# A change to a kernel

A Trainium2 kernel in Tile. Each change is traced through the code before it is run; then its result is given, and at the end why.

## The inputs

From the reference program:

~~~python
kernel_name = 'mk_gnn_resnorm_d4_gnn_r16_9bc49c'
~~~

The reference program's inputs, by name, type and shape:

~~~text
x: float32 [3125, 128]
src: int32 [50000]
dst: int32 [50000]
edge_attr_128: float32 [50000, 128]
edge_weight: float32 [50000]
L0_gnn_W1: float32 [128, 128]
L0_gnn_b1: float32 [128]
L0_gnn_W2: float32 [128, 128]
L0_gnn_b2: float32 [128]
L0_gnn_W3: float32 [128, 128]
L0_gnn_b3: float32 [128]
L1_gnn_weight_l: float32 [128, 128]
L1_gnn_weight_r: float32 [128, 128]
L1_gnn_att: float32 [1, 4, 32]
L1_gnn_bias: float32 [128]
L2_gnn_W_f: float32 [384, 128]
L2_gnn_b_f: float32 [128]
L2_gnn_W_s: float32 [384, 128]
L2_gnn_b_s: float32 [128]
L3_gnn_conv_W: float32 [10, 128, 128]
L3_gnn_conv_b: float32 [10, 128]
L3_gnn_ln_g: float32 [10, 128]
L3_gnn_ln_b: float32 [10, 128]
L3_gnn_res_W: float32 [128, 128]
L3_gnn_res_b: float32 [128]
L3_gnn_res_g: float32 [128]
L3_gnn_res_beta: float32 [128]
~~~

## The kernel

This version passes the check below. Parts that the changes do not touch are left out, as marked.

~~~python
import math
from contextlib import ExitStack
import concourse.bass as bass
import concourse.tile as tile
from concourse import mybir
from concourse._compat import with_exitstack
from concourse.masks import make_identity
F32 = mybir.dt.float32
I32 = mybir.dt.int32
BF16 = mybir.dt.bfloat16
AF = mybir.ActivationFunctionType
OP = mybir.AluOpType
AX = mybir.AxisListType
PSUM = bass.MemoryType.PSUM
DRAM = bass.MemoryType.DRAM
P = 128
D = 128
KC = 4
G = KC * P
ROWS = 7
BW = 464
CK = 5
LATE = 6
SC = 14
BLOCKS = ((0, 4), (4, 4), (8, 3), (11, 3))
SE = SC * P
NEAR = 40
SPAN = SC + 2 * NEAR
HEADS, HD = 4, 32
# ... lines 30 to 37 left out
def tile_gnn_stack(ctx: ExitStack, tc: tile.TileContext, a: dict, out: bass.AP):
    nc = tc.nc
    N = out.shape[0]
# ... lines 41 to 48 left out
    const = ctx.enter_context(tc.tile_pool(name="const", bufs=1))
    keep = ctx.enter_context(tc.tile_pool(name="keep", bufs=1))
    dram = ctx.enter_context(tc.tile_pool(name="dram", bufs=1, space=DRAM))
# ... lines 52 to 59 left out
    iota_f = const.tile([P, P], F32, name="iota_f")
    nc.gpsimd.iota(iota_f, pattern=[[1, P]], base=0, channel_multiplier=0,
# ... lines 62 to 89 left out
        tc.add_manual_dep(ins.ins, before.ins.name, ORDER, reason="their order")
# ... lines 91 to 102 left out
    def after_writers(ins, table):
        for w in writers.get(table.name, ()):
            tc.add_manual_dep(ins.ins, w.ins.name, SYNC, reason="rows that it may have written")
        return ins
    def scatter(table, index, cols, values, add):
        group = []
        for j, c in enumerate(cols):
# ... lines 110 to 112 left out
            for w in group:
                tc.declare_no_dep(s.ins, w.ins, reason="other rows of the table")
# ... lines 115 to 128 left out
    NS = NCH // SC
# ... lines 130 to 132 left out
    iota_p = const.tile([P, 1], F32, name="iota_p")
    nc.gpsimd.iota(iota_p, pattern=[[0, 1]], base=0, channel_multiplier=1,
                   allow_small_or_imprecise_dtypes=True)
    def stretches():
        dst = a["dst_r"]
        with (
            tc.tile_pool(name="sorted", bufs=1) as one,
            tc.tile_pool(name="sorted_ps", bufs=1, space=PSUM) as ps,
        ):
# ... lines 142 to 163 left out
            nc.vector.tensor_tensor(scr, run[:, :NCH], run[:, NEAR:], op=OP.is_equal)
# ... lines 165 to 175 left out
    def build():
        with (
            tc.tile_pool(name="build1", bufs=1) as b1,
            tc.tile_pool(name="build2", bufs=2) as b2,
            tc.tile_pool(name="build3", bufs=4) as b3,
            tc.tile_pool(name="build_ps", bufs=1, space=PSUM) as bps,
        ):
# ... lines 183 to 202 left out
            for g in range(NG):
                c0 = g * KC
                drow, srow, wrow = edge_rows(b2, g, held, ("dst_r", "src_r", "ew_r"))
                krow = b2.tile([P, G], F32, name="krow")
                nc.vector.scalar_tensor_tensor(krow, srow, float(NP), drow, op0=OP.mult, op1=OP.add)
                total = b3.tile([P, KC], F32, name="total")
                before = b3.tile([P, KC], F32, name="before")
                for j in range(KC):
                    kc = key[:, c0 + j:c0 + j + 1]
                    n = (j + 1) * P
                    scr = b2.tile([P, G], F32, name="scr")
                    nc.vector.scalar_tensor_tensor(scr[:, :G - j * P], krow[:, j * P:], kc, wrow[:, j * P:],
                                                   op0=OP.is_equal, op1=OP.mult,
                                                   accum_out=total[:, j:j + 1])
                    scr = b2.tile([P, G], F32, name="scr")
                    nc.vector.scalar_tensor_tensor(scr[:, :n], krow[:, :n], kc, earlier[:, G - n:],
                                                   op0=OP.is_equal, op1=OP.mult,
                                                   accum_out=before[:, j:j + 1])
                    scr = b2.tile([P, G], F32, name="scr")
                    nc.vector.scalar_tensor_tensor(scr[:, :n], drow[:, :n], dst_f[:, c0 + j:c0 + j + 1],
                                                   earlier[:, G - n:], op0=OP.is_equal, op1=OP.mult,
                                                   accum_out=before_d[:, c0 + j:c0 + j + 1])
                sp = b3.tile([P, KC], F32, name="sp")
                nc.vector.scalar_tensor_tensor(sp, before, 0.5, key_d[:, c0:c0 + KC],
                                               op0=OP.is_gt, op1=OP.mult)
                at = b3.tile([P, KC], I32, name="at")
                nc.vector.tensor_add(at, sp, key[:, c0:c0 + KC])
                scatter(adj, at, range(KC), lambda j: total[:, j:j + 1], True)
                ohl = b2.tile([P, KC, P], F32, name="ohl")
                nc.vector.tensor_tensor(ohl, iota_f[:, None, :].to_broadcast([P, KC, P]),
                                        lo[:, c0:c0 + KC, None].to_broadcast([P, KC, P]), op=OP.is_equal)
                nc.vector.tensor_mul(ohl, ohl, ew_c[:, c0:c0 + KC, None].to_broadcast([P, KC, P]))
                ohh = b2.tile([P, KC, NT], F32, name="ohh")
                nc.vector.tensor_tensor(ohh, iota_f[:, None, :NT].to_broadcast([P, KC, NT]),
                                        hi[:, c0:c0 + KC, None].to_broadcast([P, KC, NT]), op=OP.is_equal)
# ... lines 238 to 252 left out
    def norm_factors(pool, u, name):
        mv = pool.tile([P, NT, 2], F32, name=name + "_mv")
        for t in range(NT):
            st = pool.tile([P, 6], F32, name=name + "_st", bufs=4)
            nc.vector.bn_stats(st, u[:, t, :])
            nc.vector.bn_aggr(mv[:, t, :], st)
# ... lines 259 to 270 left out
    def bc(v, n):
        return v[:, None, :].to_broadcast([P, n, v.shape[-1]])
    def scaled(to, of, t0, t1):
        nc.vector.tensor_mul(to[:, t0:t1, :], of[:, t0:t1, :],
                             dinv[:, t0:t1, None].to_broadcast([P, t1 - t0, D]))
# ... lines 276 to 285 left out
    class Convolutions:
# ... lines 287 to 303 left out
        def finish(self):
            if self.late:
                self.late()
                self.late = None
        def __call__(self, xs, w, done):
            for b in range(NBK):
                c0, c1 = b * BW, min(N, b * BW + BW)
                acc = self.ps.tile([P, 512], F32, name="acc", bufs=3)
                for t in range(NT):
# ... lines 313 to 316 left out
                    nc.tensor.matmul(acc[:, :c1 - c0], xs[:, t, :], k[:, t % CK, :c1 - c0],
                                     start=(t == 0), stop=(t == NT - 1))
                    if t == LATE:
                        self.finish()
                if b % 2:
                    nc.vector.tensor_copy(self.aggT[:, c0:c1], acc[:, :c1 - c0])
                else:
                    nc.scalar.activation(self.aggT[:, c0:c1], acc[:, :c1 - c0], AF.Copy)
                def late(t0=c0 // P, t1=NT if c1 == N else c1 // P):
# ... lines 326 to 331 left out
    def dinv_rows(t0, t1):
        return dinv[:, t0:t1, None].to_broadcast([P, t1 - t0, D])
    def times_dinv_plus(to, sums, bias, t0, t1):
        for t in range(t0, t1):
            nc.vector.scalar_tensor_tensor(to[:, t - t0, :], sums[:, t - t0, :], dinv[:, t:t + 1], bias,
                                           op0=OP.mult, op1=OP.add)
    def norm(rows, v, n):
        mv = rows.tile([P, 4, 2], F32, name="mv")
        for t in range(n):
            st = rows.tile([P, 6], F32, name="st", bufs=4)
            nc.vector.bn_stats(st, v[:, t, :])
            nc.vector.bn_aggr(mv[:, t, :], st)
        rs = rows.tile([P, 4], F32, name="rs")
# ... lines 345 to 352 left out
    def l0():
        with (
            tc.tile_pool(name="l0", bufs=1) as one,
            tc.tile_pool(name="l0_rows", bufs=3) as rows,
            tc.tile_pool(name="l0_adj", bufs=4) as stream,
            tc.tile_pool(name="l0_ps", bufs=1, space=PSUM) as ps,
        ):
# ... lines 360 to 368 left out
            for i in range(3):
                def done(sums, t0, t1, i=i):
                    v = rows.tile([P, 4, D], F32, name="v")[:, :t1 - t0, :]
# ... lines 372 to 375 left out
                    else:
                        nc.vector.scalar_tensor_tensor(v, v, 0.0, x[:, t0:t1, :], op0=OP.max, op1=OP.add)
                        mv, rs = norm(rows, v, t1 - t0)
                        subtract_scale(x[:, t0:t1, :], v, mv, rs, t1 - t0)
                conv(conv.xs[i % 2], ws[i], done)
            conv.finish()
    def l1():
        with (
            tc.tile_pool(name="l1", bufs=1) as one,
            tc.tile_pool(name="l1_rows", bufs=2) as two,
            tc.tile_pool(name="l1_ahead", bufs=3) as ahead,
        ):
# ... lines 388 to 393 left out
            nc.sync.dma_start(table[:NP, :].rearrange("(t p) d -> p t d", p=P),
                              empty[:, None, :].to_broadcast([P, NT, SW]))
# ... lines 396 to 399 left out
            bias = row_bcast(one, a["L1_gnn_bias"], D, "bias")
            with tc.tile_pool(name="l1_ps0", bufs=2, space=PSUM) as ps:
# ... lines 402 to 409 left out
            with (
                tc.tile_pool(name="l1_ps_e", bufs=1, space=PSUM) as ps_e,
                tc.tile_pool(name="l1_ps_s", bufs=2, space=PSUM) as ps_s,
            ):
                held = {}
                for g in range(NG):
                    c0 = g * KC
                    drow, = edge_rows(two, g, held, ("dst_r",))
                    z = ahead.tile([P, KC, D], F32, name="z")
                    xj = ahead.tile([P, KC, D], F32, name="xj")
                    for j in range(KC):
                        gather(z[:, j, :], left, dst_i, c0 + j)
                        gather(xj[:, j, :], right, src_i, c0 + j)
                    same = two.tile([P, KC, G], F32, name="same")
                    other = two.tile([P, KC, G], F32, name="other")
                    for j in range(KC):
                        nc.vector.tensor_scalar(same[:, j, :], drow, dst_f[:, c0 + j:c0 + j + 1], None,
                                                op0=OP.is_equal)
                        nc.scalar.activation(other[:, j, :], same[:, j, :], AF.Copy, bias=-BIG, scale=BIG)
                    nc.vector.tensor_add(z, z, xj)
# ... lines 430 to 435 left out
                    for h in range(HEADS):
                        for j in range(KC):
                            i = j * HEADS + h
                            nc.tensor.transpose(erow[:, h, j * P:(j + 1) * P],
                                                e[:, i:i + 1].to_broadcast([P, P]), ident)
# ... lines 441 to 452 left out
                    nc.vector.tensor_mul(msg[:, :, :HD], xj.rearrange("p k (h d) -> p (k h) d", d=HD),
                                         w[:, :, None].to_broadcast([P, KC * HEADS, HD]))
                    nc.vector.tensor_copy(msg[:, :, HD:], w[:, :, None])
                    sums = ps_s.tile([P, KC, 256], F32, name="sums")
# ... lines 457 to 462 left out
                    for j in range(KC):
                        gather(old[:, j, :], table, dst_i, c0 + j)
# ... lines 465 to 473 left out
                    nc.vector.tensor_mul(part, sums[:, :, :HEADS * HB].rearrange("p k (h d) -> p k h d", d=HB),
                                         f[:, 1, :, :, None].to_broadcast([P, KC, HEADS, HB]))
                    o4 = old[:, :, :HEADS * HB].rearrange("p k (h d) -> p k h d", d=HB)
                    nc.vector.tensor_mul(o4, o4, f[:, 0, :, :, None].to_broadcast([P, KC, HEADS, HB]))
                    nc.vector.tensor_add(new[:, :, :HEADS * HB], old[:, :, :HEADS * HB],
                                         part.rearrange("p k h d -> p k (h d)"))
                    scatter(table, dst_w, range(c0, c0 + KC), lambda j: new[:, j, :], False)
# ... lines 481 to 487 left out
            nc.vector.tensor_mul(u.rearrange("p t (h d) -> p t h d", d=HD), f4[:, :, :, :HD],
                                 den[:, :, :, None].to_broadcast([P, NT, HEADS, HD]))
            nc.vector.tensor_add(u, u, bc(bias, NT))
            nc.vector.tensor_add(u, u, x)
            layernorm_x(one, u)
    def l2():
        with (
            tc.tile_pool(name="l2", bufs=1) as one,
            tc.tile_pool(name="l2_rows", bufs=2) as two,
            tc.tile_pool(name="l2_ahead", bufs=3) as ahead,
        ):
# ... lines 499 to 503 left out
            nc.sync.dma_start(agg.rearrange("(t p) d -> p t d", p=P),
                              zero[:, None, :].to_broadcast([P, NT + KC, D]))
# ... lines 506 to 512 left out
            with tc.tile_pool(name="l2_ps0", bufs=2, space=PSUM) as ps:
# ... lines 514 to 522 left out
            with (
                tc.tile_pool(name="l2_ps_z", bufs=2, space=PSUM) as ps_z,
                tc.tile_pool(name="l2_ps_s", bufs=2, space=PSUM) as ps_s,
            ):
                held = {}
                eaT = None
                for g in range(NG):
                    c0 = g * KC
                    drow, = edge_rows(two, g, held, ("dst_r",))
                    if g % ROWS == 0:
                        n = min(ROWS, NG - g) * G
                        eaT = two.tile([D, ROWS * G], F32, name="eaT")
                        nc.sync.dma_start(eaT[:, :n], a["ea_t"][:, g * G:g * G + n])
                    e0 = (g % ROWS) * G
                    z = ahead.tile([P, KC, 2 * D], F32, name="z")
                    zj = ahead.tile([P, KC, 2 * D], F32, name="zj")
                    for j in range(KC):
                        gather(z[:, j, :], to_dst, dst_i, c0 + j)
                        gather(zj[:, j, :], to_src, src_i, c0 + j)
                    same = two.tile([P, KC, G], F32, name="same")
                    for j in range(KC):
                        nc.vector.tensor_scalar(same[:, j, :], drow, dst_f[:, c0 + j:c0 + j + 1], None,
                                                op0=OP.is_equal)
                    pz = ps_z.tile([P, KC, 2 * D], F32, name="pz")
                    for j in range(KC):
                        nc.tensor.matmul(pz[:, j, :], eaT[:, e0 + j * P:e0 + (j + 1) * P],
                                         w2[:, 2].rearrange("k s d -> k (s d)"), start=True, stop=True)
                    nc.vector.tensor_add(z, z, zj)
                    nc.vector.tensor_add(z, z, pz)
                    gate = two.tile([P, KC, D], F32, name="gate")
                    nc.scalar.activation(gate, z[:, :, :D], AF.Sigmoid)
                    core = two.tile([P, KC, D], F32, name="core")
                    nc.scalar.activation(core, z[:, :, D:], AF.Abs)
                    nc.scalar.activation(core, core, AF.Exp, scale=-1.0)
                    nc.scalar.activation(core, core, AF.Ln, bias=1.0)
                    nc.vector.scalar_tensor_tensor(core, z[:, :, D:], 0.0, core, op0=OP.max, op1=OP.add)
                    msg = two.tile([P, KC, D], F32, name="msg")
                    nc.vector.tensor_mul(msg, gate, core)
                    sums = ps_s.tile([P, KC, D], F32, name="sums")
# ... lines 562 to 565 left out
                    add = ahead.tile([P, KC, D], F32, name="add")
                    nc.vector.tensor_copy(add, sums)
                    scatter(agg, dst_w, range(c0, c0 + KC), lambda j: add[:, j, :], True)
# ... lines 569 to 572 left out
    def moments(pool, t, ve, ac, eps):
        st = pool.tile([P, 6], F32, name="st")
        ve.bn_stats(st, t["u"])
        t["mv"] = mv = pool.tile([P, 2], F32, name="mv")
        ve.bn_aggr(mv, st)
        t["rs"] = rs = pool.tile([P, 3], F32, name="rs")
        ac.activation(rs[:, 1:2], mv[:, 1:2], AF.Ln, bias=eps)
        ac.activation(rs[:, 0:1], rs[:, 1:2], AF.Exp, scale=-0.5)
# ... lines 581 to 598 left out
    def window_shifts(pool):
        apart = pool.tile([P, P], F32, name="apart")
        nc.vector.tensor_scalar(apart, iota_f, iota_p, -1.0, op0=OP.subtract, op1=OP.mult)
# ... lines 602 to 605 left out
    def l1_sorted():
        with (
            tc.tile_pool(name="s1", bufs=1) as one,
            tc.tile_pool(name="s1_rows", bufs=2) as two,
            tc.tile_pool(name="s1_ahead", bufs=3) as ahead,
        ):
# ... lines 612 to 649 left out
            nc.vector.tensor_tensor(dl.rearrange("p (s c) -> p s c", c=SC), order,
                                    first_f[:, :NS, None].to_broadcast([P, NS, SC]), op=OP.subtract)
# ... lines 652 to 660 left out
            bias = row_bcast(one, a["L1_gnn_bias"], D, "bias")
            eps = one.tile([P, 1], F32, name="eps")
            nc.vector.memset(eps, EPS)
            apart, step = window_shifts(one)
            with tc.tile_pool(name="s1_ps0", bufs=2, space=PSUM) as ps:
                for q in range(0, NCH, P):
                    n = min(P, NCH - q)
                    pl = ps.tile([P, P], F32, name="pl")
                    nc.tensor.transpose(pl[:n, :], dl[:, q:q + n], ident)
                    lrow = two.tile([P, P], BF16, name="lrow")
                    nc.vector.tensor_copy(lrow[:n, :], pl[:n, :])
                    nc.sync.dma_start(local[q:q + n, :], lrow[:n, :])
                xT = transposed_x(one, ps)
                for t in range(NT):
                    pp = ps.tile([P, 2 * D], F32, name="pp")
                    nc.tensor.matmul(pp, xT[:, t * P:(t + 1) * P], wlr, start=True, stop=True)
                    h = two.tile([P, 2 * D], F32, name="h")
                    nc.vector.tensor_copy(h, pp)
                    parts = two.tile([P, 3, D], BF16, name="parts")
                    evict = three_parts(parts, h[:, :D])
                    nc.sync.dma_start(left[t * P:(t + 1) * P], parts)
                    nc.sync.dma_start(right[t * P:(t + 1) * P, :], h[:, D:])
# ... lines 683 to 694 stand in the diff
                    t["first"] = first_of(s)
                    t["hl"] = two.tile([P, 3, D], BF16, name="hl")
                    sp.dma_start(t["hl"], left[bass.ds(t["first"], P)])
# ... lines 698 to 704 stand in the diff
                def select(s):
                    t = st[s]
                    t["of_node"] = two.tile([P, SE], BF16, name="of_node")
# ... lines 708 to 714 stand in the diff
                    for c in range(n):
                        pe_.matmul(zT[:, c * P:(c + 1) * P], t["xj"][:, c0 + c, :], ident,
                                   start=False, stop=(c == n - 1))
                    t["leaky", b] = leaky = ahead.tile([D, 4 * P], F32, name="leaky")
                    ac.activation(leaky[:, :n * P], zT[:, :n * P], AF.Copy, scale=SLOPE)
# ... lines 720 to 726 stand in the diff
                    for c in range(n):
                        i = (c0 + c) * HEADS
                        pe_.matmul(t["pe"][:, i:i + HEADS], leaky[:, c * P:(c + 1) * P], att,
                                   start=True, stop=True)
                def keep_logits(s):
                    t = st[s]
                    t["e"] = e = ahead.tile([P, HEADS, SC], F32, name="e", bufs=4)
                    ve.tensor_copy(e, t["pe"].rearrange("p (c h) -> p h c", h=HEADS))
                    sp.dma_start(logits[:, NEAR + s * SE:NEAR + (s + 1) * SE].rearrange(
                        "h (p c) -> p h c", c=SC), e)
                def neighbours(s):
                    t = st[s]
                    t["xw"] = two.tile([P, D], F32, name="xw")
                    sp.dma_start(t["xw"], before[bass.ds(t["first"], P)])
                    t["near"] = two.tile([P, HEADS, SPAN], F32, name="near")
                    sp.dma_start(t["near"], bass.AP(
                        tensor=logits.tensor, offset=logits.offset + s * SE,
                        ap=[[SC, P], [2 * NEAR + NCH * P, HEADS], [1, SPAN]]))
                def place(s, b):
                    t, (c0, n) = st[s], BLOCKS[b]
# ... lines 747 to 753 stand in the diff
                    up = two.tile([P, HEADS, NEAR + SC], F32, name="up")
                    down = two.tile([P, HEADS, NEAR + SC], F32, name="down")
                    for h in range(HEADS):
                        ve.tensor_tensor_scan(up[:, h, :], fresh[:, s, :NEAR + SC],
                                              t["near"][:, h, :NEAR + SC], -BIG, op0=OP.add, op1=OP.max)
                        ve.tensor_tensor_scan(
                            down[:, h, ::-1], fresh[:, s, NEAR + 1:SPAN + 1][:, ::-1],
                            t["near"][:, h, NEAR:][:, ::-1], -BIG, op0=OP.add, op1=OP.max)
# ... lines 762 to 768 stand in the diff
                    if b == 0:
                        t["msg"] = two.tile([P, SC * HEADS, HB], F32, name="msg")
                    msg = t["msg"][:, c0 * HEADS:(c0 + n) * HEADS, :]
                    wf = t["w"][:, c0:c0 + n, :].rearrange("p c h -> p (c h)")[:, :, None]
                    ve.tensor_mul(msg[:, :, :HD],
                                  t["xj"][:, c0:c0 + n, :].rearrange("p c (h d) -> p (c h) d", d=HD),
                                  wf.to_broadcast([P, n * HEADS, HD]))
                    ve.tensor_copy(msg[:, :, HD:], wf)
                def carry(s):
                    t = st[s]
                    if s:
                        t["shift"] = shift = two.tile([P, P], F32, name="shift")
                        ve.tensor_scalar(shift, apart, step[:, s:s + 1], None, op0=OP.is_equal)
                def add_up(s):
                    t = st[s]
                    t["sums"] = sums = ps_s.tile([P, HEADS * HB], F32, name="sums")
                    for c in range(SC):
                        pe_.matmul(sums, t["of_edge"][:, c, :], t["msg"][:, c * HEADS:(c + 1) * HEADS, :],
                                   start=(c == 0), stop=(s == 0 and c == SC - 1))
                    if s:
                        pe_.matmul(sums, t["shift"], st[s - 1]["agg"], start=False, stop=True)
                def rows(s):
                    t = st[s]
                    t["agg"] = agg = two.tile([P, HEADS * HB], F32, name="agg")
                    ve.tensor_copy(agg, t["sums"])
                    by_head = agg.rearrange("p (h d) -> p h d", d=HB)
                    den = two.tile([P, HEADS], F32, name="den")
                    ve.tensor_scalar_max(den, by_head[:, :, HD], 1e-16)
                    ve.reciprocal(den, den)
                    t["u"] = u = two.tile([P, D], F32, name="u")
                    ve.tensor_mul(u.rearrange("p (h d) -> p h d", d=HD), by_head[:, :, :HD],
                                  den[:, :, None].to_broadcast([P, HEADS, HD]))
                    ve.tensor_add(t["xw"], t["xw"], bias)
                    ve.tensor_add(u, u, t["xw"])
                    moments(two, t, ve, ac, eps)
# ... lines 804 to 846 stand in the diff
            tc.tile_pool(name="s2", bufs=1) as one,
            tc.tile_pool(name="s2_rows", bufs=2) as two,
            tc.tile_pool(name="s2_ahead", bufs=3) as ahead,
        ):
            to_dst = dram.tile([NP + P, 3, 2 * D], BF16, name="s2_to_dst")
            to_src = dram.tile([NP, 2 * D], F32, name="s2_to_src")
            before = dram.tile([NP + P, D], F32, name="s2_before")
            after = dram.tile([NP + P, D], F32, name="s2_after")
            local = dram.tile([NCH * P], BF16, name="s2_local")
            dl = one.tile([P, NCH], F32, name="dl")
            nc.vector.tensor_tensor(dl.rearrange("p (s c) -> p s c", c=SC),
                                    dst_f.rearrange("p (s c) -> p s c", c=SC),
                                    first_f[:, :NS, None].to_broadcast([P, NS, SC]), op=OP.subtract)
            order = one.tile([P, NS, SC], I32, name="order")
            v = a["dst_r"]
            nc.sync.dma_start(order, bass.AP(tensor=v.tensor, offset=v.offset,
                                             ap=[[SC, P], [SE, NS], [1, SC]]))
            lrow = one.tile([P, NS, SC], BF16, name="lrow")
            nc.vector.tensor_tensor(lrow, order, first_f[:, :NS, None].to_broadcast([P, NS, SC]),
# ... lines 866 to 877 left out
                nc.scalar.dma_start(w2[:, :, s, :], a[name].rearrange("(r k) d -> k r d", k=D))
            b2 = one.tile([P, 2, D], F32, name="b2")
            for s, name in enumerate(("L2_gnn_b_f", "L2_gnn_b_s")):
                v = a[name]
                nc.scalar.dma_start(b2[:, s, :], bass.AP(tensor=v.tensor, offset=v.offset, ap=[[0, P], [1, D]]))
            eps = one.tile([P, 1], F32, name="eps")
            nc.vector.memset(eps, EPS)
            apart, step = window_shifts(one)
            with tc.tile_pool(name="s2_ps0", bufs=2, space=PSUM) as ps:
                xT = transposed_x(one, ps)
                for t in range(NT):
                    pp = ps.tile([P, 2, 2, D], F32, name="pp")
                    nc.tensor.matmul(pp, xT[:, t * P:(t + 1) * P], w2[:, :2], start=True, stop=True)
                    h = two.tile([P, 2, 2, D], F32, name="h")
                    nc.vector.tensor_add(h[:, 0], pp[:, 0], b2)
                    nc.scalar.activation(h[:, 1], pp[:, 1], AF.Copy)
                    parts = two.tile([P, 3, 2, D], BF16, name="parts")
                    evict = three_parts(parts, h[:, 0])
                    nc.sync.dma_start(to_src[t * P:(t + 1) * P, :].rearrange("p (s d) -> p s d", d=D), h[:, 1])
# ... lines 897 to 908 stand in the diff
                    t = st[s]
                    t["first"] = first_of(s)
                    t["td"] = two.tile([P, 3, 2 * D], BF16, name="td")
                    sp.dma_start(t["td"], to_dst[bass.ds(t["first"], P)])
                    t["xw"] = two.tile([P, D], F32, name="xw")
                    sp.dma_start(t["xw"], before[bass.ds(t["first"], P)])
                    t["zj"] = ahead.tile([P, SC, 2 * D], F32, name="zj")
                    for j in range(SC):
                        gather(t["zj"][:, j, :], to_src, src_i, s * SC + j)
# ... lines 918 to 934 stand in the diff
                        pe_.matmul(pz[:, j, :], eaT[:, e], w2[:, 2].rearrange("k s d -> k (s d)"),
                                   start=True, stop=False)
                        for i in range(3):
                            pe_.matmul(pz[:, j, :], of_node[:, e], t["td"][:, i, :],
                                       start=False, stop=(i == 2))
# ... lines 940 to 975 stand in the diff
                        ve.tensor_scalar(shift, apart, step[:, s:s + 1], None, op0=OP.is_equal)
                def add_up(s):
                    t = st[s]
                    t["sums"] = sums = ps_s.tile([P, D], F32, name="sums")
                    for j in range(SC):
                        pe_.matmul(sums, t["of_edge"][:, j, :], t["msg"][:, j, :], start=(j == 0),
                                   stop=(s == 0 and j == SC - 1))
                    if s:
                        pe_.matmul(sums, t["shift"], st[s - 1]["agg"], start=False, stop=True)
                def rows(s):
                    t = st[s]
                    t["agg"] = agg = two.tile([P, D], F32, name="agg")
                    ve.tensor_copy(agg, t["sums"])
                    t["u"] = u = two.tile([P, D], F32, name="u")
                    ve.scalar_tensor_tensor(u, t["xw"], 2.0, agg, op0=OP.mult, op1=OP.add)
                    moments(two, t, ve, ac, eps)
                def finish(s):
                    sp.dma_start(after[bass.ds(st[s]["first"], P)], normalized(two, st[s], ve))
# ... lines 994 to 1026 stand in the diff
            tc.tile_pool(name="l3", bufs=1) as one,
            tc.tile_pool(name="l3_rows", bufs=2) as rows,
            tc.tile_pool(name="l3_adj", bufs=3) as stream,
            tc.tile_pool(name="l3_ps", bufs=1, space=PSUM) as ps,
        ):
            conv = Convolutions(one, stream, ps, 10)
            wc = one.tile([D, L3, D], F32, name="wc")
            nc.scalar.dma_start(wc, a["L3_gnn_conv_W"].rearrange("l k d -> k l d"))
            wr = one.tile([D, D], F32, name="wr")
            nc.scalar.dma_start(wr, a["L3_gnn_res_W"])
            def three_rows(names):
                t = rows.tile([P, 3, D], F32, name="three", bufs=3)
                for i, v in enumerate(names):
                    nc.sync.dma_start(t[:, i, :], bass.AP(tensor=v.tensor, offset=v.offset, ap=[[0, P], [1, D]]))
                return [t[:, i, :] for i in range(3)]
            def norm_gelu(v, gain, beta, n):
                mv, rs = norm(rows, v, n)
                subtract_scale(v, v, mv, rs, n)
                nc.vector.tensor_mul(v, v, bc(gain, n))
# ... lines 1046 to 1050 left out
            for b in range(NB):
# ... lines 1052 to 1055 left out
                xT = rows.tile([P, 4, P], F32, name="xT")
# ... lines 1057 to 1060 left out
                v = rows.tile([P, 4, D], F32, name="v")[:, :t1 - t0, :]
# ... lines 1062 to 1064 left out
            for i in range(L3):
                bias, gain, beta = three_rows([a[f"L3_gnn_{n}"][i] for n in ("conv_b", "ln_g", "ln_b")])
                def done(sums, t0, t1, i=i, bias=bias, gain=gain, beta=beta):
                    n = t1 - t0
                    v = rows.tile([P, 4, D], F32, name="v")[:, :n, :]
                    times_dinv_plus(v, sums, bias, t0, t1)
# ... lines 1071 to 1075 left out
                    mv, rs = norm(rows, v, n)
                    y = rows.tile([P, 4, D], F32, name="y")
# ... lines 1078 to 1082 left out
            conv.finish()
# ... lines 1084 to 1096 left out
def kernel(**inputs):
# ... lines 1098 to 1104 left out
    src, dst, ew, ea = (given.pop(k) for k in ("src", "dst", "edge_weight", "edge_attr_128"))
# ... lines 1106 to 1124 left out
~~~

## The check

Each version is built for the chip and then run in the instruction-level simulator with its race detector on. The run must end, and the outputs must be finite and agree with the reference within bounds. A version can fail by a data race, a semaphore race, a deadlock, NaN or inf, wrong values, a read of memory that it has not written, or a refusal by the build. The simulator fills memory that was never written with NaN and refuses most reads of bytes that still belong to an earlier tile. Tile gives a tile its slot at its first write; tiles of one tag take their slots in the order in which the code first writes them, while other ready work may be reordered; a deadlock over slots is found when the kernel is built. The race detector takes semaphore waits and drains, with what follows from them, as order. Queue order serves between TensorE's matmuls and transposes, except in the row-tile case below; on another engine it does not order a compute instruction's write after an earlier compute instruction's read, whatever the distance. It also counts as data races, when nothing orders them, two engines on one PSUM bank and 32-partition quadrant, reads included; two matmuls from different row tiles of one tiling mode into one bank and quadrant; and two Pool instructions in which different Q7 cores both read or both write the same 16 partitions, the cores being counted from each operand's start partition. A wait on an engine's compute instruction covers its earlier compute instructions. Most reads of SBUF or PSUM bytes last written under another tensor's name are refused, padding included.

## Change 1, to the kernel above

~~~diff
--- before.py
+++ after.py
@@ -683,12 +683,15 @@
             with (
                 tc.tile_pool(name="s1_ps_z", bufs=3, space=PSUM) as ps_z,
                 tc.tile_pool(name="s1_ps_e", bufs=2, space=PSUM) as ps_e,
-                tc.tile_pool(name="s1_ps_s", bufs=2, space=PSUM) as ps_s,
+                tc.tile_pool(name="s1_ps_s", bufs=1, space=PSUM) as ps_s,
+                tc.tile_pool(name="s1_ps_w", bufs=1, space=PSUM) as ps_w,
             ):
                 tables = nc.scalar.preload_act_table_set("natural_log_exp_and_others")
                 follow(tables, evict)
                 pe_, ve, ac, sp = map(InOrder, (nc.tensor, nc.vector, nc.scalar, nc.sync))
                 ac.last = tables
+                iota_ps = ps_w.tile([P, P], F32, name="iota_ps")
+                ve.tensor_copy(iota_ps, iota_f)
                 st = [{} for _ in range(NS)]
                 def load(s):
                     t = st[s]
@@ -698,7 +701,7 @@
                     t["drow"] = two.tile([P, SE], BF16, name="drow")
                     sp.dma_start(t["drow"], bass.AP(tensor=local.tensor, offset=local.offset + s * SE,
                                                     ap=[[0, P], [1, SE]]))
-                    t["xj"] = one.tile([P, SC, D], F32, name="xj", bufs=5)
+                    t["xj"] = one.tile([P, SC, D], F32, name="xj", bufs=6)
                     for c in range(SC):
                         gather(t["xj"][:, c, :], right, src_o, s * SC + c)
                     t["pe"] = ps_e.tile([P, SC * HEADS], F32, name="pe")
@@ -708,7 +711,7 @@
                     ve.tensor_scalar(t["of_node"], t["drow"], iota_p, None, op0=OP.is_equal)
                 def inputs(s, b):
                     t, (c0, n) = st[s], BLOCKS[b]
-                    t["zT"] = zT = ps_z.tile([D, 4 * P], F32, name="zT")
+                    t["zT", b] = zT = ps_z.tile([D, 4 * P], F32, name="zT")
                     for i in range(3):
                         pe_.matmul(zT[:, :n * P], t["hl"][:, i, :], t["of_node"][:, c0 * P:(c0 + n) * P],
                                    start=(i == 0), stop=False)
@@ -720,7 +723,7 @@
                 def positive(s, b):
                     t, n = st[s], BLOCKS[b][1]
                     leaky = t["leaky", b]
-                    ve.tensor_max(leaky[:, :n * P], t["zT"][:, :n * P], leaky[:, :n * P])
+                    ve.tensor_max(leaky[:, :n * P], t.pop(("zT", b))[:, :n * P], leaky[:, :n * P])
                 def logit(s, b):
                     t, (c0, n) = st[s], BLOCKS[b]
                     leaky = t.pop(("leaky", b))
@@ -747,7 +750,7 @@
                     if b == 0:
                         t["of_edge"] = two.tile([P, SC, P], F32, name="of_edge")
                     ve.tensor_tensor(
-                        t["of_edge"][:, c0:c0 + n, :], iota_f[:, None, :].to_broadcast([P, n, P]),
+                        t["of_edge"][:, c0:c0 + n, :], iota_ps[:, None, :].to_broadcast([P, n, P]),
                         dl[:, s * SC + c0:s * SC + c0 + n, None].to_broadcast([P, n, P]), op=OP.is_equal)
                 def weights(s):
                     t = st[s]
@@ -762,7 +765,7 @@
                     top = two.tile([P, HEADS, SC], F32, name="top")
                     ve.tensor_max(top, up[:, :, NEAR:], down[:, :, :SC])
                     ve.tensor_sub(top, t["e"], top)
-                    t["w"] = w = two.tile([P, SC, HEADS], F32, name="w")
+                    t["w"] = w = ps_w.tile([P, SC, HEADS], F32, name="w")
                     ac.activation(w.rearrange("p c h -> p h c"), top, AF.Exp)
                 def messages(s, b):
                     t, (c0, n) = st[s], BLOCKS[b]
@@ -804,43 +807,44 @@
                 def finish(s):
                     sp.dma_start(after[bass.ds(st[s]["first"], P)], normalized(two, st[s], ve))
                     st[s] = {"agg": st[s]["agg"]}
+                NK = len(BLOCKS)
                 load(0)
                 select(0)
                 for s in range(NS + 4):
-                    for b in range(len(BLOCKS)):
+                    for b in range(NK):
                         if b == 0 and s + 1 < NS:
                             load(s + 1)
                         if s < NS:
                             inputs(s, b)
-                        if b == 0 and 0 <= s - 1 < NS:
-                            logit(s - 1, len(BLOCKS) - 1)
-                            keep_logits(s - 1)
-                        if b and s < NS:
-                            logit(s, b - 1)
+                        r, q = divmod(s * NK + b - 2, NK)
+                        if 0 <= r < NS:
+                            logit(r, q)
                         if b == 0 and 0 <= s - 3 < NS:
-                            add_up(s - 3)
-                        if b == 1 and 0 <= s - 2 < NS:
-                            neighbours(s - 2)
-                        if b == 1 and 0 <= s - 3 < NS:
-                            rows(s - 3)
-                        if b == 2 and 0 <= s - 3 < NS:
-                            finish(s - 3)
-                        if b == 2 and 0 <= s - 2 < NS:
-                            weights(s - 2)
+                            for q in range(NK):
+                                messages(s - 3, q)
+                            carry(s - 3)
+                        if b == 1:
+                            if 0 <= s - 1 < NS:
+                                keep_logits(s - 1)
+                            if 0 <= s - 3 < NS:
+                                add_up(s - 3)
+                            if s + 1 < NS:
+                                select(s + 1)
+                            if 0 <= s - 2 < NS:
+                                for q in range(NK):
+                                    place(s - 2, q)
+                        if b == 2:
+                            if 0 <= s - 2 < NS:
+                                neighbours(s - 2)
+                            if 0 <= s - 3 < NS:
+                                rows(s - 3)
+                        if b == 3:
+                            if 0 <= s - 2 < NS:
+                                weights(s - 2)
+                            if 0 <= s - 3 < NS:
+                                finish(s - 3)
                         if s < NS:
                             positive(s, b)
-                        if b < 3 and 0 <= s - 2 < NS:
-                            place(s - 2, b)
-                        if b == 3 and 0 <= s - 2 < NS:
-                            messages(s - 2, 0)
-                            place(s - 2, 3)
-                            messages(s - 2, 1)
-                            carry(s - 2)
-                            messages(s - 2, 2)
-                        if b == 3 and s + 1 < NS:
-                            select(s + 1)
-                        if b == 3 and 0 <= s - 2 < NS:
-                            messages(s - 2, 3)
             nc.sync.dma_start(x, after[:NP].rearrange("(t p) d -> p t d", p=P))
     def l2_sorted():
         with (
@@ -897,12 +901,14 @@
                     nc.sync.dma_start(to_dst[t * P:(t + 1) * P].rearrange("p i (s d) -> p i s d", d=D), parts)
             with (
                 tc.tile_pool(name="s2_ps_z", bufs=3, space=PSUM) as ps_z,
-                tc.tile_pool(name="s2_ps_s", bufs=2, space=PSUM) as ps_s,
+                tc.tile_pool(name="s2_ps_s", bufs=1, space=PSUM) as ps_s,
             ):
                 tables = nc.scalar.preload_act_table_set("natural_log_exp_and_others")
                 follow(tables, evict)
                 pe_, ve, ac, sp = map(InOrder, (nc.tensor, nc.vector, nc.scalar, nc.sync))
                 ac.last = tables
+                iota_ps = ps_s.tile([P, P], F32, name="iota_ps")
+                ve.tensor_copy(iota_ps, iota_f)
                 st = [{} for _ in range(NS)]
                 NK = len(BLOCKS)
                 def load(s):
@@ -918,17 +924,19 @@
                 def load_block(s, b):
                     t, (j0, n) = st[s], BLOCKS[b]
                     e0 = s * SE + j0 * P
-                    t["eaT", b] = eaT = ahead.tile([D, 4 * P], F32, name="eaT", bufs=5)
+                    t["eaT", b] = eaT = ahead.tile([D, 4 * P], F32, name="eaT", bufs=6)
                     sp.dma_start(eaT[:, :n * P], a["ea_t"][:, e0:e0 + n * P])
-                    t["drow", b] = drow = ahead.tile([P, 4 * P], BF16, name="drow", bufs=5)
+                    t["drow", b] = drow = ahead.tile([P, 4 * P], BF16, name="drow", bufs=6)
                     sp.dma_start(drow[:, :n * P], bass.AP(
                         tensor=local.tensor, offset=local.offset + e0, ap=[[0, P], [1, n * P]]))
+                def select(s, b):
+                    t, n = st[s], BLOCKS[b][1]
+                    t["of_node", b] = of_node = ahead.tile([P, 4 * P], BF16, name="of_node", bufs=4)
+                    ve.tensor_scalar(of_node[:, :n * P], t.pop(("drow", b))[:, :n * P], iota_p, None,
+                                     op0=OP.is_equal)
                 def products(s, b):
                     t, n = st[s], BLOCKS[b][1]
-                    of_node = ahead.tile([P, 4 * P], BF16, name="of_node")
-                    ve.tensor_scalar(of_node[:, :n * P], t.pop(("drow", b))[:, :n * P], iota_p, None,
-                                     op0=OP.is_equal)
-                    eaT = t.pop(("eaT", b))
+                    of_node, eaT = t.pop(("of_node", b)), t.pop(("eaT", b))
                     t["pz", b] = pz = ps_z.tile([P, 4, 2 * D], F32, name="pz")
                     for j in range(n):
                         e = slice(j * P, (j + 1) * P)
@@ -940,36 +948,35 @@
                 def soften(s, b):
                     t, (j0, n) = st[s], BLOCKS[b]
                     t["z", b] = z = ahead.tile([P, 4, 2 * D], F32, name="z")
-                    ve.tensor_add(z[:, :n], t.pop(("pz", b))[:, :n], t["zj"][:, j0:j0 + n])
+                    ve.tensor_add(z[:, :n], t["pz", b][:, :n], t["zj"][:, j0:j0 + n])
                     t["soft", b] = soft = ahead.tile([P, 4, 2 * D], F32, name="soft")
                     ac.activation(soft[:, :n], z[:, :n], AF.Abs)
                 def soften_more(s, b):
                     n = BLOCKS[b][1]
-                    soft = st[s]["soft", b]
+                    soft = st[s].pop(("soft", b))
                     ac.activation(soft[:, :n], soft[:, :n], AF.Exp, scale=-1.0)
-                    ac.activation(soft[:, :n], soft[:, :n], AF.Ln, bias=1.0)
+                    ac.activation(st[s]["pz", b][:, :n], soft[:, :n], AF.Ln, bias=1.0)
                 def gate_core(s, b):
                     t, n = st[s], BLOCKS[b][1]
-                    z, soft = t.pop(("z", b)), t.pop(("soft", b))
+                    z, soft = t.pop(("z", b)), t["pz", b]
                     t["gate", b] = gate = ahead.tile([P, 4, D], F32, name="gate")
                     ve.scalar_tensor_tensor(gate[:, :n], z[:, :n, :D], 0.0, soft[:, :n, :D],
                                             op0=OP.min, op1=OP.subtract)
                     ac.activation(gate[:, :n], gate[:, :n], AF.Exp)
-                    t["core", b] = core = ahead.tile([P, 4, D], F32, name="core")
-                    ve.scalar_tensor_tensor(core[:, :n], z[:, :n, D:], 0.0, soft[:, :n, D:],
+                    ve.scalar_tensor_tensor(soft[:, :n, D:], z[:, :n, D:], 0.0, soft[:, :n, D:],
                                             op0=OP.max, op1=OP.add)
                 def messages(s, b):
                     t, (j0, n) = st[s], BLOCKS[b]
                     if b == 0:
                         t["msg"] = two.tile([P, SC, D], F32, name="msg")
                     ve.tensor_mul(t["msg"][:, j0:j0 + n], t.pop(("gate", b))[:, :n],
-                                  t.pop(("core", b))[:, :n])
+                                  t.pop(("pz", b))[:, :n, D:])
                 def place(s, b):
                     t, (j0, n) = st[s], BLOCKS[b]
                     if b == 0:
                         t["of_edge"] = two.tile([P, SC, P], F32, name="of_edge")
                     ve.tensor_tensor(
-                        t["of_edge"][:, j0:j0 + n, :], iota_f[:, None, :].to_broadcast([P, n, P]),
+                        t["of_edge"][:, j0:j0 + n, :], iota_ps[:, None, :].to_broadcast([P, n, P]),
                         dl[:, s * SC + j0:s * SC + j0 + n, None].to_broadcast([P, n, P]), op=OP.is_equal)
                     if b == 3 and s:
                         t["shift"] = shift = two.tile([P, P], F32, name="shift")
@@ -994,33 +1001,37 @@
                     st[s] = {"agg": st[s]["agg"]}
                 steps = [(s, b) for s in range(NS) for b in range(NK)]
                 load(0)
-                for k in range(3):
+                for k in range(4):
                     load_block(*steps[k])
+                for k in range(2):
+                    select(*steps[k])
                 products(0, 0)
                 for k in range(len(steps) + NK):
                     s, b = divmod(k, NK)
-                    if k + 3 < len(steps):
-                        load_block(*steps[k + 3])
+                    if k + 4 < len(steps):
+                        load_block(*steps[k + 4])
                     if b == 1 and s + 1 < NS:
                         load(s + 1)
                     if k + 1 < len(steps):
                         products(*steps[k + 1])
+                    if b == 1 and s:
+                        add_up(s - 1)
                     if k < len(steps):
                         soften(s, b)
                     if 0 <= k - 1 < len(steps):
                         gate_core(*steps[k - 1])
                     if k < len(steps):
                         soften_more(s, b)
+                    if k + 2 < len(steps):
+                        select(*steps[k + 2])
+                    if s < NS:
+                        place(s, b)
                     if 0 <= k - 1 < len(steps):
                         messages(*steps[k - 1])
-                    if b == 1 and s:
-                        add_up(s - 1)
                     if b == 2 and s:
                         rows(s - 1)
                     if b == 3 and s:
                         finish(s - 1)
-                    if s < NS:
-                        place(s, b)
             nc.sync.dma_start(x, after[:NP].rearrange("(t p) d -> p t d", p=P))
     def l3():
         with (
~~~

### Trace

1. The diff, in order.
 - l1 pools: `ps_s` goes to one buffer, and a new `ps_w` has one.
 - l1: `iota_ps` is a new PSUM [128,128] F32 tile, written by `ve.tensor_copy`.
 - l1: `xj` goes from 5 to 6 buffers. `zT` is keyed by block and popped in `positive`.
 - l1: `place` reads `iota_ps`. `w` moves from SBUF to `ps_w`.
 - l1 loop: logits lag two steps; messages, carry, place, select, keep_logits, neighbours, add_up, rows, weights and finish move.
 - l2: `ps_s` has one buffer and also holds `iota_ps`. `eaT` and `drow` have 6 buffers. `select` is split from `products`, with `of_node` at 4.
 - l2: the Ln result and the core go into `pz`; `core` disappears.
 - l2 loop: load lookahead 4, select lookahead 2; `add_up` and `place` come earlier.

2. PSUM room. In l1, `zT` is 512 F32, one bank, times 3. `pe` is 56 F32, padded to a bank, times 2. `sums`, `iota_ps` and `w` take one each: 3+2+1+1+1 = 8. In l2, `pz` is 4*256*4 = 4096 B, two banks, times 3 = 6; `sums` and `iota_ps` make 8. Both fill exactly the eight banks that the Trainium skill (PSUM page) gives.

3. SBUF room. l1 adds 14*128*4 = 7168 B and drops 2*224 B of `w`. l2 adds 2*2048 (`eaT`), 2*1024 (`drow`) and 1024 (`of_node`), and drops 3*2048 (`core`): +7168-6144 = +1024 B. The residents depend on NT and NCH, whose lines are left out, so no total can be formed.

4. Operand legality. `place` has `iota_ps` in PSUM and `dl` in SBUF. `messages` in l1 has `xj` in SBUF and `w` in PSUM; `gate_core` has `z` in SBUF and `pz` in PSUM; l2 `messages` has `gate` in SBUF and `pz` in PSUM. Each has one PSUM tensor input, the limit on the PSUM page of the Trainium skill. All PSUM writes by ScalarE and VectorE are F32, as that page demands. No Pool or DMA operand touches the new PSUM tiles: `keep_logits` sends `e`, an SBUF tile.

5. First writers. `iota_ps` is fully written before any `place`. `w` is written over all 14*4 entries by the Exp before `messages` reads it. `pz` for n=3 is written at `[:, :3]` by matmul, then by Ln at `[:, :3]`, and read only there. The name stays `pz`, so no read crosses names.

6. l1 logits. The first trip, s=0, b=0, gives divmod(-2,4) = (-1,2), skipped. At s=0, b=2 it gives (0,0). At s=1, b=0 and b=1 it gives (0,2) and (0,3), and `keep_logits(0)` follows at b=1. The last, (NS-1,3), comes at s=NS, b=1. At step m, `inputs(m)` needs a third `leaky` slot while m-1 and m-2 live; m-3 was read by `logit(m-3)` at step m-1. Three buffers suffice. `zT(m)` is popped within its own step.

7. Do neighbours read logits not yet written? `neighbours(s-2)` at b=2 reads 40 elements on each side of section s-2. The later side lies in section s-1, stored by `keep_logits(s-1)` at b=1 on the same `sp` wrapper, on the tracked DRAM tile. At s=NS+1 the far side is the pad, whose filling is in left-out lines that the diff does not alter. Closed by issue position plus the tracked dependence.

8. Single-buffer `w`. `weights(s-2)` writes at s, b=3. The previous occupant, w(s-3), is read by `messages(s-3, 0..3)` at s, b=0. The release is earlier in code, so the slot wait can be met. The ScalarE write and VectorE read of that bank are joined by it. The `iota_ps` reads are in another bank.

9. Other l1 lifetimes at a middle trip s=5.
 - `load(6)` takes the slot of xj(0), last read by `messages(0)` at s=3.
 - `select(6)` at b=1 takes the slot of of_node(4), last read by `inputs(4,3)`.
 - `add_up(2)` at b=1 has messages and shift from b=0 and `of_edge(2)` from s=4, b=1. `place(3)` follows and takes the slot of of_edge(1), finished by `add_up(1)` at s=4.
 - `sums` is single: `rows(2)` at b=2 reads it before `add_up(3)` at s=6.
 - xw(3) at b=2 takes the slot of xw(1), read by `rows(1)` at s=4.
 - `finish(2)` at b=3 keeps `agg` for `add_up(3)`.
 All close backwards in code.

10. l2 block lifetimes. The prologue loads 0..3, selects 0..1 and multiplies 0. Iteration k loads k+4, multiplies k+1 (selected at k-1) and selects k+2 (drow loaded at k-2). For pz, `products(k+1)` needs the slot of k-2, whose last read is `messages(k-2)` at iteration k-1. Three slots hold k-1, k, k+1. The pops agree: `soft` in `soften_more`, `z` in `gate_core`, `pz` in `messages`. For the last block, `gate_core` and `messages` come at k=len(steps), before `add_up(NS-1)` at b=1 and `finish` at b=3.

11. Can l2 `load(s+1)` hang on `xw`, which has two buffers? It is issued at b=1 (iteration k) and takes the slot of xw(s-1), which `rows(s-1)` reads at iteration k+1. The in-order `sp` stops there. Vector work up to those rows includes `select(k+3)`, whose drow was loaded at iteration k-1, and `soften(k+1)`, whose eaT is older. `add_up(s-1)` is now before `soften(k)`, with msg finished at b=0. td(s+1) takes td(s-1), last read by `products(s-1,3)`. Nothing ahead of the rows needs a load behind the stall: no cycle.

12. PSUM hazards inside `pz`. VectorE reads pz for `z`, Abs waits for z, then Exp, then Ln writes pz: the chain orders the write after the read. `gate_core(k)` reads Ln's result one iteration later, and its second instruction writes exactly the half it reads, element on element. Meanwhile `soften_more(k+1)` writes another slot's banks. A reused pz starts each j with `start=True`, so leftover data is overwritten. j=1's start clears the bits of bank 0 only after j=0's group is complete.

13. Values. `is_equal` against an F32 copy of the iota is exact, Ln stored as F32 loses nothing against SBUF, and the formula min(z)-soft, max(z)+soft is unchanged. The table set still covers Exp and Ln; Abs is also as before.

14. Forecast. No printed line yields a fault. The riskiest new access is Ln writing back into `pz` and staying there until `messages`. It closes by the z → Abs → Exp → Ln chain and by `messages(k-2)` preceding `products(k+1)`. What remains is the unformed SBUF total in l1 and the exactly full PSUM. A pass is expected.

Verdict before the run: it passes the check (chance of passing: 88 in 100).

### Result

The version passed the check. It also gave the right result on a Trainium2 chip.

## Why change 1 passed

A near version produced NaN or inf:

~~~text
NonfiniteError: s1_logits_6630 has 312 nan elements, 0.6482712765957447%
~~~

From that version to this one:

~~~diff
--- before.py
+++ after.py
@@ -702,5 +702,5 @@
                     sp.dma_start(t["drow"], bass.AP(tensor=local.tensor, offset=local.offset + s * SE,
                                                     ap=[[0, P], [1, SE]]))
-                    t["xj"] = one.tile([P, SC, D], F32, name="xj", bufs=5)
+                    t["xj"] = one.tile([P, SC, D], F32, name="xj", bufs=6)
                     for c in range(SC):
                         gather(t["xj"][:, c, :], right, src_o, s * SC + c)
@@ -820,26 +820,28 @@
                         if 0 <= r < NS:
                             logit(r, q)
-                        if b == 0 and 0 <= s - 2 < NS:
-                            neighbours(s - 2)
+                        if b == 0 and 0 <= s - 3 < NS:
                             for q in range(NK):
-                                place(s - 2, q)
-                            carry(s - 2)
-                        if b == 0 and 0 <= s - 3 < NS:
-                            add_up(s - 3)
+                                messages(s - 3, q)
+                            carry(s - 3)
                         if b == 1:
                             if 0 <= s - 1 < NS:
                                 keep_logits(s - 1)
                             if 0 <= s - 3 < NS:
-                                rows(s - 3)
+                                add_up(s - 3)
                             if s + 1 < NS:
                                 select(s + 1)
+                            if 0 <= s - 2 < NS:
+                                for q in range(NK):
+                                    place(s - 2, q)
                         if b == 2:
+                            if 0 <= s - 2 < NS:
+                                neighbours(s - 2)
+                            if 0 <= s - 3 < NS:
+                                rows(s - 3)
+                        if b == 3:
                             if 0 <= s - 2 < NS:
                                 weights(s - 2)
                             if 0 <= s - 3 < NS:
                                 finish(s - 3)
-                        if b == 3 and 0 <= s - 2 < NS:
-                            for q in range(NK):
-                                messages(s - 2, q)
                         if s < NS:
                             positive(s, b)
~~~

The easiest place to break is the look-ahead of `neighbours(s - 2)`. For each partition and head it reads a window of SPAN = 94 logits from DRAM. The windows of the last three partitions reach into section s-1, the last one by NEAR = 40, and that section is stored only by `keep_logits(s - 1)`. In this version that store is under `if b == 1` and `neighbours(s - 2)` is under `if b == 2` of the same trip, so the bytes have a writer earlier in the code, and Tile tracks that writer.

The near version called `neighbours(s - 2)` under `b == 0`, ahead of `keep_logits(s - 1)` at `b == 1`. No dependence that Tile adds makes a read wait for a write later in the code. Its count fits exactly. One load holds 128 * 4 * 94 = 48128 elements, and 312 of them is 0.648%. A section's writes end at offset 40 + 1792 = 1832. Partition 127 reads up to 1871 (40 unwritten), 126 up to 1857 (26), 125 up to 1843 (12) and 124 only up to 1829. That is 78 per head, 312 over four heads.

The deciding rule comes from the code and the check's statement: on the `sp` wrapper order follows the code, and unwritten memory is NaN. `place`, `weights`, `messages` and `add_up` each moved one step later too, and `place` now stands before the read. The deferred `messages` keeps `xj` alive longer. With `bufs=6`, `load(s + 1)` takes the slot of xj(s-5), last read in trip s-2. Five buffers would give it that of xj(s-4), last read in trip s-1, which is also earlier in the code, so the sixth buffer is no part of the repair of the NaN.

The trace in hindsight. The forecast was right. Step 7 decided it: it put `keep_logits(s-1)` at b=1 before `neighbours(s-2)` at b=2, the order that the near version lacked.

Step 3 is false. It says "2*2048 (`eaT`), 2*1024 (`drow`)" and "+1024 B". Each tag grows by one buffer, 5 to 6, so the change is 2048 + 1024 + 1024 - 6144 = -2048 B.

The slot counts of steps 6, 9, 10 and 11 recount correctly.

Step 7's pad after the last section and step 3's l1 total rested on left-out lines. The pass settles the pad for the simulated inputs, and the build settles the space and the exactly full PSUM. The chip run gave the right result as well.

To carry over. When a software pipeline's stages are moved, check each load that reaches into the next section's data: the store of that section must stand earlier in the code, in the same trip or before, because a read placed ahead of its writer gets no wait.
